# A change to a kernel

A Trainium2 kernel in raw Bass. Each change is traced through the code before it is run; then its result is given, and at the end why.

## The inputs

From the reference program:

~~~python
kernel_name = 'mk_prb_d2_jaxref_r8_37a456'
~~~

The reference program's inputs, by name, type and shape:

~~~text
L0_attn_x: float32 [32, 256, 128]
L0_attn_Wq: float32 [128, 128]
L0_attn_Wk: float32 [128, 128]
L0_attn_Wv: float32 [128, 128]
L0_attn_Wo: float32 [128, 128]
L0_ffn_gate_w: float32 [12, 128]
L0_ffn_expert_bias: float32 [12]
L0_ffn_w1: float32 [8, 256, 128]
L0_ffn_w2: float32 [8, 128, 256]
L1_attn_Wq: float32 [4, 128, 128]
L1_attn_Wk: float32 [4, 128, 128]
L1_attn_Wv: float32 [4, 128, 128]
L1_attn_Wg: float32 [4, 128, 128]
L1_attn_Wo: float32 [4, 128, 128]
L1_attn_W1: float32 [4, 128, 256]
L1_attn_W2: float32 [4, 256, 128]
L1_attn_ln_scale: float32 [128]
L1_attn_ln_bias: float32 [128]
L1_attn_gn_scale: float32 [4, 128]
L1_attn_gn_bias: float32 [4, 128]
L1_ffn_gate_w: float32 [8, 128]
L1_ffn_w_up: float32 [8, 384, 128]
L1_ffn_w_down: float32 [8, 128, 192]
L1_ffn_sg_gate: float32 [192, 128]
L1_ffn_sg_up: float32 [192, 128]
L1_ffn_sg_down: float32 [128, 192]
~~~

## The kernel

This version passes the check below. Parts that the changes do not touch are left out, as marked.

~~~python
from contextlib import ExitStack
import numpy as np
import concourse.bass as bass
from concourse import mybir
P = 128
F32 = mybir.dt.float32
F32R = mybir.dt.float32r
BF16 = mybir.dt.bfloat16
I32 = mybir.dt.int32
U32 = mybir.dt.uint32
ALU = mybir.AluOpType
ACT = mybir.ActivationFunctionType
AX = mybir.AxisListType
T = 256
NB = 2
TOK = NB * T
NT = TOK // P
D = 128
H0, DH0 = 16, 8
H1, DH1, L1 = 8, 16, 4
HG, HR = 4, 32
RM, RS = 24, 26
SPLITS = [("k", 0), ("k", 1), ("q", 0), ("q", 1), ("k", 2), ("k", 3), ("q", 2), ("q", 3)]
SPLIT_BANK = [0, 2, 1, 3] * 2
E0, EALL0 = 8, 12
E1 = 8
BLK = 384
EPS = 1e-5
BIG = -1e30
EARLY = 5
HEAD_LAYER = 1
HEAD_STEPS = 9
BODY_STEPS = 57
class Sig:
    def __init__(self, sem, per_pass):
        self.sem, self.per_pass = sem, per_pass
    def at(self, it, n):
        return it * self.per_pass + n
def shape_constants():
    def bf16_bits(t):
        return (t.view(np.uint32) >> 16).astype(np.uint16)
# ... lines 42 to 51 left out
    def factors(high, low, scale=1.0):
        hi, lo = np.isin(row, high), np.isin(row, low)
        return (np.stack([hi * 1.0 - lo, lo * 1.0], 1) * scale).astype(f)
# ... lines 55 to 78 left out
    c["iota"] = np.tile(np.arange(16, dtype=f)[None, None], (P, NT, 1)).reshape(P, NT * 16)
# ... lines 80 to 89 left out
def program(nc, x, out, w):
    passes = x.shape[0] // TOK
    with ExitStack() as ctx:
        def sb(name, shape, dt=F32):
            return ctx.enter_context(nc.sbuf_tensor(name, shape, dt))
        sigs = {}
        def sig(name, per_pass):
            sigs[name] = Sig(ctx.enter_context(nc.semaphore(name)), per_pass)
            return sigs[name]
        W = {n: sb("s_" + n, list(a.shape), a.dtype) for n, a in w.items()}
# ... lines 100 to 124 left out
        Kg = sb("Kg", [P, 2, TOK])
        with nc.sbuf_tensor("Kr", [P, H0, TOK], F32R) as Kr:
# ... lines 127 to 129 left out
        mx = sb("mx", [P, NB, 2, H0, 1])
        NPR = 8
        Pr = sb("Pr", [P, NPR, BLK])
        Osb = sb("Osb", [P, 4, TOK])
        On = sb("On", [P, 4, TOK])
        rc = sb("rc", [P, T])
        th = sb("th", [P, 2, TOK])
        hf = sb("hf", [P, 4, TOK])
        x1 = sb("x1", [P, NT, D])
        X = sb("X", [P, NT, D])
# ... lines 140 to 145 left out
        Z = Osb[:, 2:4]
# ... lines 147 to 150 left out
        bank = [ctx.enter_context(nc.psum_tensor(f"bank{i}", [P, 512], F32)) for i in range(8)]
        weights_in = ctx.enter_context(nc.semaphore("weights_in"))
        set_up = ctx.enter_context(nc.semaphore("set_up"))
        fold_ps = ctx.enter_context(nc.semaphore("fold_ps"))
# ... lines 155 to 171 left out
        NLN = NB * (1 + 2 * L1)
# ... lines 173 to 180 left out
        gap_ready = sig("gap_ready", 1)
        tanh_ready = sig("tanh_ready", 1)
        kq0_ps = sig("kq0_ps", len(SPLITS))
        high_ready = sig("high_ready", len(SPLITS))
        split_ready = sig("split_ready", len(SPLITS))
        v_ps = sig("v_ps", 1)
        k_ready = sig("k_ready", H0)
        v_ready = sig("v_ready", 1)
        NP1 = 12
        rows_ps = sig("rows_ps", NB * NP1)
        rows_max = sig("rows_max", NB * NP1)
        maxT_ps = sig("maxT_ps", NB)
        max_wide = sig("max_wide", NB)
        max_high = sig("max_high", 2 * NB)
        max_split = sig("max_split", 2 * NB)
        q_shifted = sig("q_shifted", 2 * NB)
        cols_ps = sig("cols_ps", NB * H0)
        exp_ready = sig("exp_ready", NB * H0)
        NG = NB * H0 // 4
# ... lines 200 to 208 left out
        hid_ready = sig("hid_ready", 2 * E0)
# ... lines 210 to 218 left out
        LB = L1 * NB
# ... lines 220 to 229 left out
        KD, KA = 5, 3
# ... lines 231 to 244 left out
        z_weighed = sig("z_weighed", LB)
        z_ready = sig("z_ready", LB)
        wo_ps = sig("wo_ps", LB)
        ffh_ps = sig("ffh_ps", LB)
        gelu_ready = sig("gelu_ready", LB)
        w2_ps = sig("w2_ps", LB)
        mx_wide = Pr[:, 0:3].rearrange("p n c -> p (n c)")[:, 0:2 * H0 * HR]
        pieces = []
        def couple(a, c):
            return [("gate", a, c), ("up", a, c + 1)]
        base = 3 * (E1 // 2)
        for pair in range(E1 // 2):
            if pair == 0:
# ... lines 258 to 270 left out
        def slot(l, s):
            i = sum(len(layer) for layer in plan[:l]) + s
            last = l == L1 - 1 and s == len(plan[l]) - 1
            return pieces[starts[i]:len(pieces) if last else starts[i + 1]]
        def down_blocks(e):
            pair, odd = (e // 2, e % 2)
            a = 3 * pair + odd
            b = 3 * pair + 2 if e < E1 else base + 1
            return [(a, 2 * e), (b, 2 * e + 1)]
        A_bank = [bank[0], bank[2]]
        B_bank = [bank[1], bank[3]]
        late = []
        for e in range(EARLY, E0 - 1):
            late += [("up", e, 0), ("up", e, 1), ("down", e, 0), ("down", e, 1)]
        late = late[:3] + [late[4], late[3], late[5]] + late[6:] if len(late) > 4 else late
        late_at = [-1, -1, 2, 4, 7, 12, 15, 18]
        def late_pieces(n):
            return [piece for piece, at in zip(late, late_at) if at == n]
        def item(n):
            b, i = n // NP1, n % NP1
            g, j = i // 3, i % 3
            return (b, 0, g, HG * g, HG) if j == 0 else (b, 1, g, HG * g + 2 * (j - 1), 2)
        def half(b):
            return slice(b * T, (b + 1) * T)
        def tiles(b):
            return range(2 * b, 2 * b + 2)
        def pair_view(t):
            return t[:, 0:TOK].rearrange("p (q t) -> p q t", q=2)
# ... lines 299 to 303 left out
            def load(p):
                sp.dma_start(x_in[:], x[bass.ds(p * TOK, TOK), :].rearrange("(k p) c -> p k c", p=P)).then_inc(x_loaded.sem, 16)
            def store(p):
                sp.wait_ge(out_ready.sem, out_ready.at(p, 1))
                sp.dma_start(out[bass.ds(p * TOK, TOK), :].rearrange("(k p) c -> p k c", p=P), X[:]).then_inc(stored.sem, 16)
                sp.wait_ge(stored.sem, stored.at(p, 16))
                sp.sem_inc(out_free.sem, 1)
# ... lines 311 to 318 left out
        def _(pe):
            mm = nc.tensor.matmul
            pe.wait_ge(weights_in, 16 * len(w))
            for l in range(L1):
                mm(bank[l][:, 0:P], W["wvT1"][:, l * P:(l + 1) * P], W["centre"][:, :], start=True, stop=True).then_inc(fold_ps, 1)
            pe.wait_ge(set_up, 3)
            def transposes(dst, col, src, tiles):
                for j, k in enumerate(tiles):
                    last = nc.tensor.transpose(dst[:, col + j * P:col + (j + 1) * P], src[:, k, :], W["ident"][:, :])
                return last
            def by_token(dst, lhs, rhs_blocks, tiles, col=0):
                for i, k in enumerate(tiles):
                    n = len(rhs_blocks)
                    for j in range(n):
                        last = mm(dst[:, col + i * P:col + (i + 1) * P], lhs[j][:, k * P:(k + 1) * P], rhs_blocks[j],
                                  start=(j == 0), stop=(j == n - 1))
                return last
            def four_heads(dst, col, values, probs, first, second):
                for r in range(4):
                    mm(dst[32 * r:32 * r + 32, col:col + T], values[r][0], probs[r][:, first:first + T], start=True, stop=False, skip_group_check=True)
                for r in range(4):
                    last = mm(dst[32 * r:32 * r + 32, col + P:col + T], values[r][1], probs[r][:, second:second + P], start=False, stop=True,
                              skip_group_check=True)
                return last
            def up0(p, e, m):
                if e:
                    pe.wait_ge(hid_ready.sem, hid_ready.at(p, 2 * e + m - 1))
                c = (2 * e + m) * P
                mm(bank[4 + m][:, :], W["w1"][:, c:c + P], xnT0[:, :], start=True, stop=True).then_inc(up_ps.sem, 1)
            def down0(p, e, b):
                pe.wait_ge(hid_ready.sem, hid_ready.at(p, 2 * e + 2))
                if e or b:
                    pe.wait_ge(down_added.sem, down_added.at(p, NB * e + b))
                else:
                    pe.wait_ge(logits0_read.sem, logits0_read.at(p, 1))
                by_token(bank[6], [hf[:, 2 * (e % 2) + m] for m in range(2)],
                         [W["w2"][:, (2 * e + m) * P:(2 * e + m + 1) * P] for m in range(2)], tiles(b), b * T).then_inc(down_ps.sem, 1)
# ... lines 356 to 389 left out
                    up0(nxt, a, c)
                else:
                    down0(nxt, a, c)
            def project0(p, parts):
                for j in parts:
                    kind, g = SPLITS[j]
                    if j >= 4:
                        pe.wait_ge(split_ready.sem, split_ready.at(p, j - 3))
                    dst = bank[SPLIT_BANK[j]]
                    if kind == "k":
                        for b in range(NB):
                            mm(dst[:, half(b)], W["pos_rows"][:, :].bitcast(BF16), W["pos"][:, :].bitcast(BF16), start=(b == 0), stop=False,
                               skip_group_check=True)
                    mm(dst[:, :], W["w" + kind][:, g * P:(g + 1) * P], xnT0[:, :], start=(kind == "q"), stop=True,
                       skip_group_check=True).then_inc(kq0_ps.sem, 1)
                if 7 in parts:
                    by_token(bank[7], [xnT0], [W["wv"][:, :]], range(NT)).then_inc(v_ps.sem, 1)
            def first_block(it):
                def run_late(n):
                    for kind, e, c in late_pieces(n):
                        (up0 if kind == "up" else down0)(it, e, c)
                run_late(-1)
                for n in range(NB * NP1):
                    b, t_tile, g, h, cnt = item(n)
                    if n < NP1:
                        pe.wait_ge(k_ready.sem, k_ready.at(it, h + cnt))
                        pe.wait_ge(split_ready.sem, split_ready.at(it, 5 if n == 0 else 7 if g < 3 else 8))
                    if n >= 3:
                        pe.wait_ge(rows_max.sem, rows_max.at(it, n - 2))
                    dst = bank[n % 3][:, :].rearrange("p (h s) -> p h s", h=cnt)
                    width = P * (1 + t_tile)
                    mm(dst, Qg[:, g, b * T + t_tile * P:b * T + (t_tile + 1) * P],
                       Kr[:, h:h + cnt, b * T:b * T + width], start=True, stop=False, skip_group_check=True)
                    mm(dst[:, :, width - P:width], ident_bf, W["mask_q"][:, 0:cnt * P].bitcast(BF16).rearrange("p (h s) -> p h s", h=cnt),
                       start=False, stop=True, skip_group_check=True).then_inc(rows_ps.sem, 1)
                    run_late(n)
                    if n % NP1 == NP1 - 1:
                        pe.wait_ge(max_wide.sem, max_wide.at(it, b + 1))
                        if b == 0:
                            pe.wait_ge(v_ready.sem, v_ready.at(it, 1))
                        else:
                            pe.wait_ge(max_split.sem, max_split.at(it, 2 * b))
                        for g in range(4):
                            for k in range(2):
                                c = (2 * (g % 2) + k) * P
                                last = nc.tensor.transpose(bank[3 if g < 2 else 7][:, c:c + P],
                                                           mx_wide[:, (4 * k + g) * P:(4 * k + g + 1) * P], W["ident"][:, :])
                        last.then_inc(maxT_ps.sem, 1)
                def weigh(G):
                    b, q = G // 4, G % 4
                    pe.wait_ge(exp_ready.sem, exp_ready.at(it, 4 * G + 4))
                    if G == 0:
                        pe.wait_ge(max_split.sem, max_split.at(it, 2 * NB))
                    if b and q % 2 == 0:
                        pe.wait_ge(pv_copied.sem, pv_copied.at(it, 1 + q // 2))
                    heads = range(4 * q, 4 * q + 4)
                    four_heads(bank[3 if q < 2 else 7], (q % 2) * T,
                               [(Vx[:, 2 * b, h, :], Vx[:, 2 * b + 1, h, :]) for h in heads],
                               [Pr[:, h % NPR] for h in heads], P, 0).then_inc(pv_ps.sem, 1)
                def sum_rows(b, dst):
                    pe.wait_ge(pv_copied.sem, pv_copied.at(it, 2 * b + 2))
                    for q in range(4):
                        last = mm(dst[32 * q:32 * q + 32, 0:T], W["sum_rows"][:, :], Osb[:, q, half(b)], start=True, stop=True)
                    last.then_inc(sums_ps.sem, 1)
                def spread(b, banks):
                    pe.wait_ge(sums_inv.sem, sums_inv.at(it, b + 1))
                    for q in range(4):
                        last = mm(banks[q // 2][:, (q % 2) * T:(q % 2 + 1) * T], W["spread"][:, q * P:(q + 1) * P], rc[:, :], start=True, stop=True)
                        if q % 2:
                            last.then_inc(spread_ps.sem, 1)
                def project(b, dst):
                    pe.wait_ge(o_ready.sem, o_ready.at(it, 2 * b + 2))
                    by_token(dst, [On[:, q] for q in range(4)], [W["wo"][:, q * P:(q + 1) * P] for q in range(4)],
                             tiles(b)).then_inc(y0_ps.sem, 1)
                for G in range(NG):
                    for h in range(4 * (G % 4), 4 * (G % 4) + 4):
                        b = G // 4
                        n = b * H0 + h
                        dst = bank[n % 3]
                        if n >= 3:
                            pe.wait_ge(exp_ready.sem, exp_ready.at(it, n - 2))
                        if n % H0 == 0:
                            pe.wait_ge(q_shifted.sem, q_shifted.at(it, 2 * b + 2))
                        for j in range(2):
                            k0 = b * T + (1 - j) * P
                            mm(dst[:, j * T:(j + 1) * T], Kr[:, h, k0:k0 + P], Qg[:, h // HG, half(b)],
                               start=(j == 0), stop=False, skip_group_check=True)
                        mm(dst[:, P:P + T], ident_bf, W["mask_k"][:, :].bitcast(BF16), start=False, stop=True,
                           skip_group_check=True).then_inc(cols_ps.sem, 1)
                    if G:
                        weigh(G - 1)
                    if G == 1:
                        run_late(NB * NP1)
                    if G == 5:
                        sum_rows(0, bank[4])
                    if G == 6:
                        pe.wait_ge(down_added.sem, down_added.at(it, NB * (E0 - 1)))
                        spread(0, [bank[5], bank[6]])
                    if G == 7:
# ... lines 489 to 498 left out
            def second_block(it, nxt):
                def turn_input(b):
                    pe.wait_ge(xn_ready.sem, xn_ready.at(it, b + 1))
                    transposes(bank[7 - b], 0, xn, tiles(b)).then_inc(xnT_ps.sem, 1)
                def fill(l, s):
                    for piece in slot(l, s):
                        run(piece, it, nxt)
                turn_input(0)
                for l in range(L1):
                    def turn(which, b, dst):
                        n = (2 * l + which) * NB + b + 1
                        pe.wait_ge(ln_ready.sem, ln_ready.at(it, n))
                        transposes(dst, 0, xh, tiles(b)).then_inc(lnT_ps.sem, 1)
# ... lines 512 to 525 left out
                    def gates(b):
                        m = NB * l + b
                        pe.wait_ge(q1_rot.sem, q1_rot.at(it, m + 1))
                        for q in range(2):
                            last = mm(A_bank[b][:, q * T:(q + 1) * T], W["wg1"][:, (2 * l + q) * P:(2 * l + q + 1) * P], hT[:, half(b)], start=True, stop=True)
                        last.then_inc(g_ps.sem, 1)
# ... lines 532 to 544 left out
                    def retain(b, q):
                        m = NB * l + b
                        pe.wait_ge(att_ready.sem, att_ready.at(it, m * H1 + 4 * q + 4))
                        heads = range(4 * q, 4 * q + 4)
                        four_heads(A_bank[b], q * T, [(Vr[:, 2 * b, h, :], Vr[:, 2 * b + 1, h, :]) for h in heads],
                                   [Pr[:, h] for h in heads], 0, T).then_inc(ret_ps.sem, 1)
                    def variances(b):
                        m = NB * l + b
                        pe.wait_ge(ret_copied.sem, ret_copied.at(it, m + 1))
                        for k in range(2):
                            for q in range(2):
                                c = (2 * k + q) * 4
                                last = mm(B_bank[b][:, c:c + 4], sq[:, q, (2 * b + k) * P:(2 * b + k + 1) * P], W["mean_sq"][:, :], start=True, stop=True)
                        last.then_inc(var_ps.sem, 1)
                    def spread_roots(b):
                        m = NB * l + b
                        pe.wait_ge(roots_wide.sem, roots_wide.at(it, m + 1))
                        for q in range(2):
                            for k in range(2):
                                last = nc.tensor.transpose(B_bank[b][:, (2 * q + k) * P:(2 * q + k + 1) * P],
                                                           rsx[:, b, (2 * k + q) * 4:(2 * k + q) * 4 + 4, :].rearrange("p r c -> p (r c)"),
                                                           W["ident"][:, :])
                        last.then_inc(rootsT_ps.sem, 1)
                    def out_project(b):
                        m = NB * l + b
                        pe.wait_ge(z_ready.sem, z_ready.at(it, m + 1))
                        by_token(A_bank[b], [Z[:, q] for q in range(2)],
                                 [W["wo1"][:, (2 * l + q) * P:(2 * l + q + 1) * P] for q in range(2)], tiles(b)).then_inc(wo_ps.sem, 1)
                    def hidden(b):
                        pe.wait_ge(lnT_ready.sem, lnT_ready.at(it, (2 * l + 1) * NB + b + 1))
                        for j in range(2):
                            last = mm(A_bank[b][:, j * T:(j + 1) * T], W["w11"][:, (2 * l + j) * P:(2 * l + j + 1) * P], hT[:, half(b)], start=True, stop=True)
                        last.then_inc(ffh_ps.sem, 1)
                    def last_product(b):
                        pe.wait_ge(gelu_ready.sem, gelu_ready.at(it, NB * l + b + 1))
                        by_token(B_bank[b], [Hh[:, j] for j in range(2)],
                                 [W["w21"][:, (2 * l + j) * P:(2 * l + j + 1) * P] for j in range(2)], tiles(b)).then_inc(w2_ps.sem, 1)
# ... lines 582 to 645 left out
        def _(act):
            A = nc.scalar.activation
            act.wait_ge(weights_in, 16 * len(w))
            act.wait_ge(fold_ps, L1)
            for l in range(L1):
                last = A(wv_c[:, l * P:(l + 1) * P], bank[l][:, 0:P], ACT.Copy)
            last.then_inc(set_up, 1)
            def silu0(p, e, m):
                act.wait_ge(up_ps.sem, up_ps.at(p, 2 * e + m + 1))
                A(hf[:, 2 * (e % 2) + m], bank[4 + m][:, :], ACT.Silu).then_inc(hid_ready.sem, 1)
            def run(piece, p, nxt):
                kind, a, c = piece
                if kind == "gate":
                    act.wait_ge(gate1_ps.sem, gate1_ps.at(p, a + 1))
                    if a >= 2:
                        act.wait_ge(hid1_ready.sem, hid1_ready.at(p, a - 1))
                    A(th[:, a % 2], bank[4][:, :], ACT.Silu).then_inc(silu1_ready.sem, 1)
                elif nxt is None:
                    return
                elif kind == "turn0":
                    act.wait_ge(xnT0_ps.sem, xnT0_ps.at(nxt, 1))
                    A(xnT0[:, :], bank[6][:, :], ACT.Copy).then_inc(xnT0_ready.sem, 1)
                elif kind == "up0":
                    silu0(nxt, a, c)
                    if a == 0 and c == 1:
                        act.wait_ge(gap0_ready.sem, gap0_ready.at(nxt, 1))
                        A(gth[:, :], gd[:, :], ACT.Tanh, scale=0.5).then_inc(tanh0_ready.sem, 1)
            def first_block(it):
                for j in range(len(SPLITS)):
                    kind, g = SPLITS[j]
                    act.wait_ge(kq0_ps.sem, kq0_ps.at(it, j + 1))
                    if j >= 2:
                        act.wait_ge(split_ready.sem, split_ready.at(it, j - 1))
                    bias = W["bias_q"][:, g:g + 1] if kind == "q" else W["bias_k"][:, 0:1]
                    A(th[:, j % 2].bitcast(F32R), bank[SPLIT_BANK[j]][:, :], ACT.Identity, bias=bias,
                      scale=W["split_" + kind][:, 0:1]).then_inc(high_ready.sem, 1)
                act.wait_ge(v_ps.sem, v_ps.at(it, 1))
                A(Vx[:, :, :, 0:DH0], bank[7][:, :].rearrange("p (k h d) -> p k h d", k=NT, h=H0), ACT.Copy).then_inc(v_ready.sem, 1)
                def silu_late(parts):
                    for n in parts:
                        for kind, e, c in late_pieces(n):
                            if kind == "up":
                                silu0(it, e, c)
                def max_highs(b):
                    act.wait_ge(maxT_ps.sem, maxT_ps.at(it, b + 1))
                    for j in range(2):
                        if b == 0:
                            act.wait_ge(split_ready.sem, split_ready.at(it, 7 + j))
                        else:
                            act.wait_ge(q_shifted.sem, q_shifted.at(it, j + 1))
                        A(th[:, j].bitcast(F32R), bank[3 + 4 * j][:, :], ACT.Copy, scale=W["split_m"][:, 0:1]).then_inc(max_high.sem, 1)
                silu_late(range(-1, NP1))
                max_highs(0)
                silu_late(range(NP1, NB * NP1))
                max_highs(1)
                def copy_o(i):
                    act.wait_ge(pv_ps.sem, pv_ps.at(it, 2 * i + 2))
                    b, q = i // 2, 2 * (i % 2)
                    A(Osb[:, q:q + 2, half(b)], pair_view(bank[3 if q == 0 else 7]), ACT.Copy).then_inc(pv_copied.sem, 1)
                for G in range(NG):
                    for n in range(4 * G, 4 * G + 4):
                        act.wait_ge(cols_ps.sem, cols_ps.at(it, n + 1))
                        if n % 4 == 0 and n >= NPR:
                            act.wait_ge(pv_ps.sem, pv_ps.at(it, G - 1))
                        A(Pr[:, n % NPR], bank[n % 3][:, P:P + BLK], ACT.Exp).then_inc(exp_ready.sem, 1)
                    if G in (2, 4, 6):
                        copy_o(G // 2 - 1)
                copy_o(3)
                for m in range(2):
                    silu0(it, E0 - 1, m)
            def second_block(it, nxt):
                def turned_input(b):
                    act.wait_ge(xnT_ps.sem, xnT_ps.at(it, b + 1))
                    A(xnT[:, half(b)], bank[7 - b][:, 0:T], ACT.Copy).then_inc(xnT_ready.sem, 1)
                def fill(l, s):
                    for piece in slot(l, s):
                        run(piece, it, nxt)
                turned_input(0)
                for l in range(L1):
                    def turned(which, b, src):
                        act.wait_ge(lnT_ps.sem, lnT_ps.at(it, (2 * l + which) * NB + b + 1))
                        A(hT[:, half(b)], src[:, 0:T], ACT.Identity, bias=W["ln_b"][:, 0:1], scale=W["ln_s"][:, 0:1]).then_inc(lnT_ready.sem, 1)
                    def values(b):
                        act.wait_ge(v1_ps.sem, v1_ps.at(it, NB * l + b + 1))
                        A(Vr[:, 2 * b:2 * b + 2, :, 0:DH1], bank[7][:, 0:T].rearrange("p (k h d) -> p k h d", k=2, h=H1), ACT.Copy).then_inc(v1_ready.sem, 1)
                    def mask_keys(b):
                        act.wait_ge(k1_sum.sem, k1_sum.at(it, NB * l + b + 1))
                        for h in range(KD, H1):
                            A(Km[:, h, half(b)], Kh[:, half(b)], ACT.Copy, scale=W["head_mask"][:, h:h + 1]).then_inc(k1_act.sem, 1)
                    def gates(b):
                        act.wait_ge(g_ps.sem, g_ps.at(it, NB * l + b + 1))
                        A(Gs[:, :, half(b)], pair_view(A_bank[b]), ACT.Silu).then_inc(g_ready.sem, 1)
                    def scale_gates(b):
                        m = NB * l + b
                        act.wait_ge(g_ready.sem, g_ready.at(it, m + 1))
                        act.wait_ge(q1_ready.sem, q1_ready.at(it, m + 1))
                        act.wait_ge(k1_sum.sem, k1_sum.at(it, m + 1))
                        for j, name in enumerate(("gn_s", "gn_b")):
                            for q in range(2):
                                c = 2 * l + q
                                last = A(qr[:, b, j, q * T:(q + 1) * T], Gs[:, q, half(b)], ACT.Copy, scale=W[name][:, c:c + 1])
                        last.then_inc(g_scaled.sem, 1)
                    def retained(b):
                        act.wait_ge(ret_ps.sem, ret_ps.at(it, 2 * (NB * l + b) + 2))
                        A(sq[:, :, half(b)], pair_view(A_bank[b]), ACT.Square)
                        A(Osb[:, 0:2, half(b)], pair_view(A_bank[b]), ACT.Copy).then_inc(ret_copied.sem, 1)
                    def gelu(b):
                        act.wait_ge(ffh_ps.sem, ffh_ps.at(it, NB * l + b + 1))
                        A(Hh[:, :, half(b)], pair_view(A_bank[b]), ACT.Gelu_apprx_tanh).then_inc(gelu_ready.sem, 1)
                    turned(0, 0, A_bank[0])
# ... lines 756 to 770 left out
                    if l == 0:
                        act.wait_ge(gap_ready.sem, gap_ready.at(it, 1))
                        A(gth[:, :], gd[:, :], ACT.Tanh, scale=0.5).then_inc(tanh_ready.sem, 1)
                    fill(l, 4)
                    retained(0)
# ... lines 776 to 795 left out
        def _(pool):
            G = nc.gpsimd
# ... lines 798 to 800 left out
            G.memset(Vx[:, :, :, DH0:DH0 + 1], 1.0).then_inc(set_up, 1)
            pool.wait_ge(weights_in, 16 * len(w))
            def head_roots(p):
                for b in range(NB):
                    k = slice(2 * b, 2 * b + 2)
                    pool.wait_ge(stats0.sem, stats0.at(p, b + 1))
                    G.tensor_tensor(ln_v0[:, k, 0], mv0[:, k, 1], W["eps"][:, 0:2], ALU.add).then_inc(eps0.sem, 1)
                    pool.wait_ge(eps0.sem, eps0.at(p, b + 1))
                    G.tensor_tensor(ln_r0[:, k, 0], ln_v0[:, k, 0], W["minus_half"][:, 0:2], ALU.pow).then_inc(root0.sem, 1)
            def roots(it, n, b):
                k = slice(2 * b, 2 * b + 2)
                pool.wait_ge(ln_stats.sem, ln_stats.at(it, n + 1))
                G.tensor_tensor(ln_v[:, k, 0], mv[:, k, 1], W["eps"][:, 0:2], ALU.add).then_inc(ln_eps.sem, 1)
                pool.wait_ge(ln_eps.sem, ln_eps.at(it, n + 1))
                G.tensor_tensor(ln_r[:, k, 0], ln_v[:, k, 0], W["minus_half"][:, 0:2], ALU.pow).then_inc(ln_root.sem, 1)
            def one_pass(it, nxt):
                for b in range(NB):
                    for j in range(2):
                        pool.wait_ge(max_split.sem, max_split.at(it, 2 * b + j + 1))
                        q = Qg[:, 2 * j:2 * j + 2, half(b)]
                        G.tensor_tensor(q, q, pair_view(th[:, j]).bitcast(F32R), ALU.add).then_inc(q_shifted.sem, 1)
# ... lines 822 to 842 left out
        def _(dve):
            V = nc.vector
# ... lines 845 to 847 left out
            def head_link(p, ins):
                steps[0] += 1
                ins.then_inc(head_step.sem, 1)
                dve.wait_ge(head_step.sem, head_step.at(p, steps[0]))
            def body_link(p, ins):
                steps[1] += 1
                ins.then_inc(body_step.sem, 1)
                dve.wait_ge(body_step.sem, body_step.at(p, steps[1]))
            def settle():
                V.memset(settled[:, :], 0.0)
            def statistics(link, p, b, src, st, mv):
                for k in tiles(b):
                    last = V.bn_stats(st[:, k], src[:, k])
                link(p, last)
                settle()
                for k in tiles(b):
                    last = V.bn_aggr(mv[:, k], st[:, k])
                return last
            def scaled(b, src, dst, mv, ln_r):
                for k in tiles(b):
                    last = V.tensor_scalar(dst[:, k], src[:, k], mv[:, k, 0:1], ln_r[:, k], ALU.subtract, ALU.mult)
                return last
# ... lines 870 to 884 left out
            def weights_of_experts(link, p, n, dst):
                V.tensor_scalar(gw[:, 0], gth[:, :], 0.5, 0.5, ALU.mult, ALU.add)
                link(p, V.tensor_scalar(gw[:, 1], gth[:, :], -0.5, 0.5, ALU.mult, ALU.add))
                for j in range(2):
                    last = V.tensor_tensor(ge[:, j, :, 0:n], ge[:, j, :, 0:n], gw[:, j].unsqueeze(2).to_broadcast([P, NT, n]), ALU.mult)
                link(p, last)
                link(p, V.tensor_tensor(dst[:, :, 0:n], ge[:, 0, :, 0:n], ge[:, 1, :, 0:n], ALU.add))
            def logits_of(n):
                return bank[6][:, 0:NT * 16].rearrange("p (k e) -> p k e", k=NT)[:, :, 0:n]
            def add0(p, e, b, dst):
                dve.wait_ge(down_ps.sem, down_ps.at(p, NB * e + b + 1))
                if e:
                    dve.wait_ge(down_added.sem, down_added.at(p, NB * e + b - 1))
                for k in tiles(b):
                    last = V.scalar_tensor_tensor(dst[:, k], bank[6][:, k * P:(k + 1) * P], comb0[:, k, e:e + 1], acc[:, k], ALU.mult, ALU.add)
                last.then_inc(down_added.sem, 1)
            def head_statistics(p):
                dve.wait_ge(x_loaded.sem, x_loaded.at(p, 16))
                steps[0] = 0
                for b in range(NB):
                    statistics(head_link, p, b, x_in, st0, mv0).then_inc(stats0.sem, 1)
            def head_normalise(p):
                for b in range(NB):
                    dve.wait_ge(stats0.sem, stats0.at(p, b + 1))
                    dve.wait_ge(root0.sem, root0.at(p, b + 1))
                    last = scaled(b, x_in, xn0, mv0, ln_r0)
                last.then_inc(xn0_ready.sem, 1)
            def run(piece, p, nxt):
                kind, a, c = piece
                if kind == "up":
                    dve.wait_ge(silu1_ready.sem, silu1_ready.at(p, a + 1))
                    dve.wait_ge(up1_ps.sem, up1_ps.at(p, a + 1))
                    V.tensor_tensor(hf[:, a % 4], th[:, a % 2], bank[5][:, :], ALU.mult).then_inc(hid1_ready.sem, 1)
                elif kind == "down":
                    dve.wait_ge(down1_ps.sem, down1_ps.at(p, NB * a + c + 1))
# ... lines 920 to 943 left out
            def by_half(t, b):
                return t[:, 2 * b:2 * b + 2].rearrange("p k c -> p (k c)")
            def stats(it, n, b, src):
                statistics(body_link, it, b, src, st, mv).then_inc(ln_stats.sem, 1)
            def normalise(it, n, b, src, dst, ready):
                dve.wait_ge(ln_stats.sem, ln_stats.at(it, n + 1))
                dve.wait_ge(ln_root.sem, ln_root.at(it, n + 1))
                scaled(b, src, dst, mv, ln_r).then_inc(ready.sem, 1)
            def first_block(it):
                steps[1] = 0
                for j in range(len(SPLITS)):
                    kind, g = SPLITS[j]
                    dst = Kg[:, g % 2].bitcast(F32R) if kind == "k" else Qg[:, g]
                    dve.wait_ge(high_ready.sem, high_ready.at(it, j + 1))
                    V.scalar_tensor_tensor(dst, bank[SPLIT_BANK[j]][:, :], W["split_" + kind][:, 1:2],
                                           th[:, j % 2].bitcast(F32R), ALU.mult, ALU.add).then_inc(split_ready.sem, 1)
                    if kind == "k":
                        dve.wait_ge(split_ready.sem, split_ready.at(it, j + 1))
                        for h in range(g * HG, (g + 1) * HG):
                            V.tensor_scalar(Kr[:, h], dst, W["head_mask0"][:, h % HG:h % HG + 1], None,
                                            ALU.mult).then_inc(k_ready.sem, 1)
                def add_late(n):
                    for kind, e, c in late_pieces(n):
                        if kind == "down":
                            add0(it, e, c, acc)
                def split_max(b):
                    for j in range(2):
                        dve.wait_ge(max_high.sem, max_high.at(it, 2 * b + j + 1))
                        V.scalar_tensor_tensor(th[:, j].bitcast(F32R), bank[3 + 4 * j][:, :], W["split_m"][:, 1:2],
                                               th[:, j].bitcast(F32R), ALU.mult, ALU.add).then_inc(max_split.sem, 1)
                add_late(-1)
                for n in range(NB * NP1):
                    b, k, g, h, cnt = item(n)
                    dve.wait_ge(rows_ps.sem, rows_ps.at(it, n + 1))
                    V.tensor_reduce(mx[:, b, k, h:h + cnt], bank[n % 3][:, :].rearrange("p (h s) -> p h s", h=cnt),
                                    AX.X, ALU.max).then_inc(rows_max.sem, 1)
                    if n % NP1 == NP1 - 1:
                        dve.wait_ge(rows_max.sem, rows_max.at(it, n + 1))
                        if b:
                            dve.wait_ge(maxT_ps.sem, maxT_ps.at(it, b))
                        V.tensor_copy(mx_wide.rearrange("p (h r) -> p h r", r=HR), mx[:, b].rearrange("p k h r -> p (k h) r").to_broadcast([P, 2 * H0, HR])).then_inc(max_wide.sem, 1)
                    if n:
                        add_late(n - 1)
                    if n == NP1 + 2:
                        split_max(0)
                add_late(NB * NP1 - 1)
                split_max(1)
                add_late(NB * NP1)
                def invert_sums(b, src):
                    dve.wait_ge(sums_ps.sem, sums_ps.at(it, b + 1))
                    V.reciprocal(rc[:, :], src[:, 0:T]).then_inc(sums_inv.sem, 1)
                def divide(b, banks):
                    for j in range(2):
                        dve.wait_ge(spread_ps.sem, spread_ps.at(it, 2 * b + j + 1))
                        V.tensor_tensor(On[:, 2 * j:2 * j + 2, half(b)], Osb[:, 2 * j:2 * j + 2, half(b)], pair_view(banks[j]), ALU.mult).then_inc(o_ready.sem, 1)
                invert_sums(0, bank[4])
                divide(0, [bank[5], bank[6]])
                dve.wait_ge(y0_ps.sem, y0_ps.at(it, 1))
                dve.wait_ge(down_added.sem, down_added.at(it, NB * (E0 - 1)))
                V.tensor_tensor(by_half(acc, 0), by_half(acc, 0), bank[4][:, 0:T], ALU.add).then_inc(y0_added.sem, 1)
                invert_sums(1, bank[0])
                dve.wait_ge(y0_added.sem, y0_added.at(it, 1))
                add0(it, E0 - 1, 0, x1)
                dve.wait_ge(down_added.sem, down_added.at(it, NB * E0 - 1))
                stats(it, 0, 0, x1)
                divide(1, [bank[1], bank[2]])
# ... lines 1010 to 1014 left out
                dve.wait_ge(y0_ps.sem, y0_ps.at(it, 2))
                dve.wait_ge(down_added.sem, down_added.at(it, NB * E0))
                body_link(it, V.tensor_tensor(by_half(x1, 1), by_half(acc, 1), bank[3][:, 0:T], ALU.add))
                stats(it, 2, 1, x1)
# ... lines 1019 to 1022 left out
            def second_block(it, nxt):
                def fill(l, s):
                    for piece in slot(l, s):
                        run(piece, it, nxt)
                for l in range(L1):
                    def rotate(b):
                        m = NB * l + b
                        dve.wait_ge(kk_ps.sem, kk_ps.at(it, m + 1))
                        body_link(it, V.tensor_tensor(qr[:, b, 1], B_bank[b][:, :], W["rope"][:, 2 * T:4 * T], ALU.mult))
                        V.tensor_tensor(Kh[:, half(b)], qr[:, b, 1, 0:T], qr[:, b, 1, T:2 * T], ALU.add).then_inc(k1_sum.sem, 1)
                        dve.wait_ge(qq_ps.sem, qq_ps.at(it, m + 1))
                        V.tensor_tensor(qr[:, b, 0], A_bank[b][:, :], W["rope"][:, 0:2 * T], ALU.mult).then_inc(q1_rot.sem, 1)
                        dve.wait_ge(k1_sum.sem, k1_sum.at(it, m + 1))
                        for h in range(KD):
                            V.tensor_scalar(Km[:, h, half(b)], Kh[:, half(b)], W["head_mask"][:, h:h + 1], None, ALU.mult).then_inc(k1_dve.sem, 1)
                    def causal(b, heads):
                        for h in heads:
                            n = (NB * l + b) * H1 + h
                            dve.wait_ge(att_ps.sem, att_ps.at(it, n + 1))
                            if b and h % 4 == 0:
                                dve.wait_ge(ret_ps.sem, ret_ps.at(it, 2 * NB * l + h // 4 + 1))
                            src = B_bank[b] if h % 2 == 0 else bank[7]
                            V.tensor_tensor(Pr[:, h], src[:, 0:BLK], W["causal"][:, :], ALU.mult).then_inc(att_ready.sem, 1)
                    def read_variances(b):
                        m = NB * l + b
                        dve.wait_ge(var_ps.sem, var_ps.at(it, m + 1))
                        V.tensor_scalar(rv[:, b], B_bank[b][:, 0:16], EPS, None, ALU.add).then_inc(var_read.sem, 1)
                    def widen_roots(b):
                        m = NB * l + b
                        dve.wait_ge(var_root.sem, var_root.at(it, m + 1))
                        V.tensor_copy(rsx[:, b], rr[:, b].unsqueeze(2).to_broadcast([P, 16, 32])).then_inc(roots_wide.sem, 1)
                    def weigh_gates(b):
                        m = NB * l + b
                        dve.wait_ge(g_scaled.sem, g_scaled.at(it, m + 1))
                        dve.wait_ge(ret_copied.sem, ret_copied.at(it, m + 1))
                        V.tensor_tensor(Z[:, :, half(b)], Osb[:, 0:2, half(b)], pair_view(qr[:, b, 0]), ALU.mult).then_inc(z_weighed.sem, 1)
                    def group_norm(b):
                        m = NB * l + b
                        dve.wait_ge(z_weighed.sem, z_weighed.at(it, m + 1))
                        dve.wait_ge(rootsT_ps.sem, rootsT_ps.at(it, m + 1))
                        body_link(it, V.tensor_tensor(Z[:, :, half(b)], Z[:, :, half(b)], pair_view(B_bank[b]), ALU.mult))
                        V.tensor_tensor(Z[:, :, half(b)], Z[:, :, half(b)], pair_view(qr[:, b, 1]), ALU.add).then_inc(z_ready.sem, 1)
                    def add_retention(b):
                        dve.wait_ge(wo_ps.sem, wo_ps.at(it, NB * l + b + 1))
                        body_link(it, V.tensor_tensor(by_half(Yr, b), by_half(xn if l == 0 else X, b), A_bank[b][:, 0:T], ALU.add))
                        stats(it, NB * (2 + 2 * l) + b, b, Yr)
                    def add_ffn(b):
                        if l == 0 and b == 0:
                            dve.wait_ge(out_free.sem, out_free.at(it, 1))
                        dve.wait_ge(w2_ps.sem, w2_ps.at(it, NB * l + b + 1))
                        body_link(it, V.tensor_tensor(by_half(X, b), by_half(Yr, b), B_bank[b][:, 0:T], ALU.add))
                        if l + 1 < L1:
                            stats(it, NB * (3 + 2 * l) + b, b, X)
# ... lines 1076 to 1141 left out
    def z(*s):
        return np.zeros(s, f)
# ... lines 1144 to 1178 left out
    up, half = a["L1_ffn_w_up"], 192
# ... lines 1180 to 1197 left out
def kernel(**inputs):
# ... lines 1199 to 1205 left out
    w = {n: nc.dram_tensor("w_" + n, v.shape, mybir.dt.from_np(v.dtype), kind="ExternalInput").ap() for n, v in arrays.items()}
    x = np.ascontiguousarray(a["L0_attn_x"].reshape(-1, D))
    x_dram = nc.dram_tensor("x", x.shape, F32, kind="ExternalInput").ap()
    out = nc.dram_tensor("out", x.shape, F32, kind="ExternalOutput").ap()
# ... lines 1210 to 1215 left out
~~~

## The check

Each version is built for the chip and then run in the instruction-level simulator with its race detector on. The run must end, and the outputs must be finite and agree with the reference within bounds. A version can fail by a data race, a semaphore race, a deadlock, NaN or inf, wrong values, a read of memory that it has not written, or a refusal by the build. The simulator fills memory that was never written with NaN and refuses most reads of bytes that still belong to an earlier tile. The race detector takes semaphore waits and drains, with what follows from them, as order. Queue order serves between TensorE's matmuls and transposes, except in the row-tile case below; on another engine it does not order a compute instruction's write after an earlier compute instruction's read, whatever the distance. It also counts as data races, when nothing orders them, two engines on one PSUM bank and 32-partition quadrant, reads included; two matmuls from different row tiles of one tiling mode into one bank and quadrant; and two Pool instructions in which different Q7 cores both read or both write the same 16 partitions, the cores being counted from each operand's start partition. A wait on an engine's compute instruction covers its earlier compute instructions. Most reads of SBUF or PSUM bytes last written under another tensor's name are refused, padding included.

## Change 1, to the kernel above

~~~diff
--- before.py
+++ after.py
@@ -184,7 +184,8 @@
         high_ready = sig("high_ready", len(SPLITS))
         split_ready = sig("split_ready", len(SPLITS))
         v_ps = sig("v_ps", 1)
-        k_ready = sig("k_ready", H0)
+        k_ready = sig("k_ready", H0 - 4)
+        k_ready_act = sig("k_ready_act", 4)
         v_ready = sig("v_ready", 1)
         NP1 = 12
         rows_ps = sig("rows_ps", NB * NP1)
@@ -248,7 +249,8 @@
         ffh_ps = sig("ffh_ps", LB)
         gelu_ready = sig("gelu_ready", LB)
         w2_ps = sig("w2_ps", LB)
-        mx_wide = Pr[:, 0:3].rearrange("p n c -> p (n c)")[:, 0:2 * H0 * HR]
+        mx_wide = [On[:, 2 * b:2 * b + 2].rearrange("p n c -> p (n c)") for b in range(NB)]
+        MAX_BANK = [(3, 7), (4, 5)]
         pieces = []
         def couple(a, c):
             return [("gate", a, c), ("up", a, c + 1)]
@@ -283,7 +285,7 @@
         for e in range(EARLY, E0 - 1):
             late += [("up", e, 0), ("up", e, 1), ("down", e, 0), ("down", e, 1)]
         late = late[:3] + [late[4], late[3], late[5]] + late[6:] if len(late) > 4 else late
-        late_at = [-1, -1, 2, 4, 7, 12, 15, 18]
+        late_at = [-2, -2, -1, 2, 5, 10, 14, 18]
         def late_pieces(n):
             return [piece for piece, at in zip(late, late_at) if at == n]
         def item(n):
@@ -393,6 +395,9 @@
             def project0(p, parts):
                 for j in parts:
                     kind, g = SPLITS[j]
+                    if j == 4:
+                        for what, e, c in late_pieces(-2):
+                            up0(p, e, c)
                     if j >= 4:
                         pe.wait_ge(split_ready.sem, split_ready.at(p, j - 3))
                     dst = bank[SPLIT_BANK[j]]
@@ -408,11 +413,25 @@
                 def run_late(n):
                     for kind, e, c in late_pieces(n):
                         (up0 if kind == "up" else down0)(it, e, c)
+                def turn_maxima(b):
+                    pe.wait_ge(max_wide.sem, max_wide.at(it, b + 1))
+                    if b == 0:
+                        pe.wait_ge(v_ready.sem, v_ready.at(it, 1))
+                        pe.wait_ge(split_ready.sem, split_ready.at(it, len(SPLITS)))
+                    else:
+                        pe.wait_ge(hid_ready.sem, hid_ready.at(it, 2 * (E0 - 1)))
+                    for g in range(4):
+                        for k in range(2):
+                            c = (2 * (g % 2) + k) * P
+                            last = nc.tensor.transpose(bank[MAX_BANK[b][g // 2]][:, c:c + P],
+                                                       mx_wide[b][:, (4 * k + g) * P:(4 * k + g + 1) * P], W["ident"][:, :])
+                    last.then_inc(maxT_ps.sem, 1)
                 run_late(-1)
                 for n in range(NB * NP1):
                     b, t_tile, g, h, cnt = item(n)
                     if n < NP1:
-                        pe.wait_ge(k_ready.sem, k_ready.at(it, h + cnt))
+                        pe.wait_ge(k_ready.sem, k_ready.at(it, (HG - 1) * (g + 1)))
+                        pe.wait_ge(k_ready_act.sem, k_ready_act.at(it, g + 1))
                         pe.wait_ge(split_ready.sem, split_ready.at(it, 5 if n == 0 else 7 if g < 3 else 8))
                     if n >= 3:
                         pe.wait_ge(rows_max.sem, rows_max.at(it, n - 2))
@@ -423,23 +442,13 @@
                     mm(dst[:, :, width - P:width], ident_bf, W["mask_q"][:, 0:cnt * P].bitcast(BF16).rearrange("p (h s) -> p h s", h=cnt),
                        start=False, stop=True, skip_group_check=True).then_inc(rows_ps.sem, 1)
                     run_late(n)
-                    if n % NP1 == NP1 - 1:
-                        pe.wait_ge(max_wide.sem, max_wide.at(it, b + 1))
-                        if b == 0:
-                            pe.wait_ge(v_ready.sem, v_ready.at(it, 1))
-                        else:
-                            pe.wait_ge(max_split.sem, max_split.at(it, 2 * b))
-                        for g in range(4):
-                            for k in range(2):
-                                c = (2 * (g % 2) + k) * P
-                                last = nc.tensor.transpose(bank[3 if g < 2 else 7][:, c:c + P],
-                                                           mx_wide[:, (4 * k + g) * P:(4 * k + g + 1) * P], W["ident"][:, :])
-                        last.then_inc(maxT_ps.sem, 1)
+                    if n == NP1 + 1:
+                        turn_maxima(0)
                 def weigh(G):
                     b, q = G // 4, G % 4
                     pe.wait_ge(exp_ready.sem, exp_ready.at(it, 4 * G + 4))
                     if G == 0:
-                        pe.wait_ge(max_split.sem, max_split.at(it, 2 * NB))
+                        pe.wait_ge(max_split.sem, max_split.at(it, 2))
                     if b and q % 2 == 0:
                         pe.wait_ge(pv_copied.sem, pv_copied.at(it, 1 + q // 2))
                     heads = range(4 * q, 4 * q + 4)
@@ -468,6 +477,8 @@
                         dst = bank[n % 3]
                         if n >= 3:
                             pe.wait_ge(exp_ready.sem, exp_ready.at(it, n - 2))
+                        else:
+                            pe.wait_ge(rows_max.sem, rows_max.at(it, NB * NP1 - 2 + n))
                         if n % H0 == 0:
                             pe.wait_ge(q_shifted.sem, q_shifted.at(it, 2 * b + 2))
                         for j in range(2):
@@ -476,7 +487,9 @@
                                start=(j == 0), stop=False, skip_group_check=True)
                         mm(dst[:, P:P + T], ident_bf, W["mask_k"][:, :].bitcast(BF16), start=False, stop=True,
                            skip_group_check=True).then_inc(cols_ps.sem, 1)
-                    if G:
+                    if G == 0:
+                        turn_maxima(1)
+                    else:
                         weigh(G - 1)
                     if G == 1:
                         run_late(NB * NP1)
@@ -671,21 +684,28 @@
                         act.wait_ge(gap0_ready.sem, gap0_ready.at(nxt, 1))
                         A(gth[:, :], gd[:, :], ACT.Tanh, scale=0.5).then_inc(tanh0_ready.sem, 1)
             def first_block(it):
+                def silu_late(parts):
+                    for n in parts:
+                        for kind, e, c in late_pieces(n):
+                            if kind == "up":
+                                silu0(it, e, c)
                 for j in range(len(SPLITS)):
                     kind, g = SPLITS[j]
+                    if j == 4:
+                        silu_late([-2])
                     act.wait_ge(kq0_ps.sem, kq0_ps.at(it, j + 1))
                     if j >= 2:
                         act.wait_ge(split_ready.sem, split_ready.at(it, j - 1))
                     bias = W["bias_q"][:, g:g + 1] if kind == "q" else W["bias_k"][:, 0:1]
                     A(th[:, j % 2].bitcast(F32R), bank[SPLIT_BANK[j]][:, :], ACT.Identity, bias=bias,
                       scale=W["split_" + kind][:, 0:1]).then_inc(high_ready.sem, 1)
+                    if j in (2, 3, 6, 7):
+                        act.wait_ge(split_ready.sem, split_ready.at(it, j - 1))
+                        g = SPLITS[j - 2][1]
+                        A(Kr[:, HG * g + HG - 1], Kg[:, g % 2].bitcast(F32R), ACT.Copy,
+                          scale=W["head_mask0"][:, HG - 1:HG]).then_inc(k_ready_act.sem, 1)
                 act.wait_ge(v_ps.sem, v_ps.at(it, 1))
                 A(Vx[:, :, :, 0:DH0], bank[7][:, :].rearrange("p (k h d) -> p k h d", k=NT, h=H0), ACT.Copy).then_inc(v_ready.sem, 1)
-                def silu_late(parts):
-                    for n in parts:
-                        for kind, e, c in late_pieces(n):
-                            if kind == "up":
-                                silu0(it, e, c)
                 def max_highs(b):
                     act.wait_ge(maxT_ps.sem, maxT_ps.at(it, b + 1))
                     for j in range(2):
@@ -693,11 +713,10 @@
                             act.wait_ge(split_ready.sem, split_ready.at(it, 7 + j))
                         else:
                             act.wait_ge(q_shifted.sem, q_shifted.at(it, j + 1))
-                        A(th[:, j].bitcast(F32R), bank[3 + 4 * j][:, :], ACT.Copy, scale=W["split_m"][:, 0:1]).then_inc(max_high.sem, 1)
-                silu_late(range(-1, NP1))
+                        A(th[:, j].bitcast(F32R), bank[MAX_BANK[b][j]][:, :], ACT.Copy, scale=W["split_m"][:, 0:1]).then_inc(max_high.sem, 1)
+                silu_late(range(-1, NP1 + 1 + 1))
                 max_highs(0)
-                silu_late(range(NP1, NB * NP1))
-                max_highs(1)
+                silu_late(range(NP1 + 1 + 1, NB * NP1))
                 def copy_o(i):
                     act.wait_ge(pv_ps.sem, pv_ps.at(it, 2 * i + 2))
                     b, q = i // 2, 2 * (i % 2)
@@ -708,6 +727,8 @@
                         if n % 4 == 0 and n >= NPR:
                             act.wait_ge(pv_ps.sem, pv_ps.at(it, G - 1))
                         A(Pr[:, n % NPR], bank[n % 3][:, P:P + BLK], ACT.Exp).then_inc(exp_ready.sem, 1)
+                    if G == 0:
+                        max_highs(1)
                     if G in (2, 4, 6):
                         copy_o(G // 2 - 1)
                 copy_o(3)
@@ -955,11 +976,13 @@
                     kind, g = SPLITS[j]
                     dst = Kg[:, g % 2].bitcast(F32R) if kind == "k" else Qg[:, g]
                     dve.wait_ge(high_ready.sem, high_ready.at(it, j + 1))
+                    if kind == "k" and g >= 2:
+                        dve.wait_ge(k_ready_act.sem, k_ready_act.at(it, g - 1))
                     V.scalar_tensor_tensor(dst, bank[SPLIT_BANK[j]][:, :], W["split_" + kind][:, 1:2],
                                            th[:, j % 2].bitcast(F32R), ALU.mult, ALU.add).then_inc(split_ready.sem, 1)
                     if kind == "k":
                         dve.wait_ge(split_ready.sem, split_ready.at(it, j + 1))
-                        for h in range(g * HG, (g + 1) * HG):
+                        for h in range(g * HG, (g + 1) * HG - 1):
                             V.tensor_scalar(Kr[:, h], dst, W["head_mask0"][:, h % HG:h % HG + 1], None,
                                             ALU.mult).then_inc(k_ready.sem, 1)
                 def add_late(n):
@@ -969,7 +992,7 @@
                 def split_max(b):
                     for j in range(2):
                         dve.wait_ge(max_high.sem, max_high.at(it, 2 * b + j + 1))
-                        V.scalar_tensor_tensor(th[:, j].bitcast(F32R), bank[3 + 4 * j][:, :], W["split_m"][:, 1:2],
+                        V.scalar_tensor_tensor(th[:, j].bitcast(F32R), bank[MAX_BANK[b][j]][:, :], W["split_m"][:, 1:2],
                                                th[:, j].bitcast(F32R), ALU.mult, ALU.add).then_inc(max_split.sem, 1)
                 add_late(-1)
                 for n in range(NB * NP1):
@@ -979,12 +1002,10 @@
                                     AX.X, ALU.max).then_inc(rows_max.sem, 1)
                     if n % NP1 == NP1 - 1:
                         dve.wait_ge(rows_max.sem, rows_max.at(it, n + 1))
-                        if b:
-                            dve.wait_ge(maxT_ps.sem, maxT_ps.at(it, b))
-                        V.tensor_copy(mx_wide.rearrange("p (h r) -> p h r", r=HR), mx[:, b].rearrange("p k h r -> p (k h) r").to_broadcast([P, 2 * H0, HR])).then_inc(max_wide.sem, 1)
+                        V.tensor_copy(mx_wide[b].rearrange("p (h r) -> p h r", r=HR), mx[:, b].rearrange("p k h r -> p (k h) r").to_broadcast([P, 2 * H0, HR])).then_inc(max_wide.sem, 1)
                     if n:
                         add_late(n - 1)
-                    if n == NP1 + 2:
+                    if n == NP1 + 1 + 3:
                         split_max(0)
                 add_late(NB * NP1 - 1)
                 split_max(1)
~~~

### Trace

1. Hunks in order.
 - Signals: `k_ready` drops to 12 per pass; `k_ready_act` (4) is new.
 - `mx_wide` moves from `Pr[:, 0:3]` to two halves of `On`; `MAX_BANK` is (3,7), (4,5).
 - `late_at` shifts, with a new place -2.
 - `project0` issues the -2 up products before j = 4 (banks 4, 5).
 - PE `first_block`: `turn_maxima(0)` after n = 13, new k waits, removed maxima block.
 - `weigh(0)` waits for `max_split` 2 instead of 4. The first three column products wait on `rows_max`. `turn_maxima(1)` follows column group 0.
 - ACT: `silu_late([-2])` at j = 4, four Kr heads, and `max_highs(1)` after the exps of G = 0.
 - DVE: a wait on `k_ready_act`, three heads per group, a new `mx_wide`, and `split_max(0)` at n = 16.

2. k counts. DVE increments `k_ready` for `range(g*HG, (g+1)*HG-1)`: 3 × 4 = 12, equal to `H0 - 4`. PE waits `(HG-1)*(g+1)` = 3, 6, 9, 12. ACT increments `k_ready_act` at j = 2, 3, 6, 7, giving 1 to 4 for g = 0, 1, 2, 3, heads 3, 7, 11, 15. PE waits `g + 1`. Every head has one writer and a covered reader; column products follow on the same PE queue.

3. Does ACT read the right Kg? At j = 2 it waits `split_ready` 1 (k0); j = 3: 2 (k1); j = 6: 5 (k2); j = 7: 6 (k3). `SPLITS[j-2]` gives exactly these. DVE overwrites Kg[:, 0] at j = 4 only after `k_ready_act` 1, and Kg[:, 1] at j = 5 after 2. ACT reaches those increments needing only kq0_ps 3 and 4 and splits 1 and 2, so no cycle forms. For the next pass, DVE's j = 0 waits on `high_ready` from a later ACT instruction, which covers the old Kg reads.

4. Can DVE's own overwrite of Kg race with its tensor_scalar reads? At j = 4, `high_ready` 5 follows ACT's wait on `split_ready` 3, whose DVE instruction follows the j = 0 masks. At j = 5, `split_ready` 4 does the same for j = 1. Ordered.

5. Kr was opened in a `with` that closes, so its bytes are shared with other tensors. Could ACT's first write at j = 2 hit a live reader of the last pass? Its wait on `split_ready` 1 follows all of DVE's second block, including `add_ffn`'s last `w2_ps` wait, so PE's reads of the last layer are covered transitively. The operand is legal: a Copy with a per-partition scale from SBUF, F32R to F32R, with `head_mask0` column 3.

6. `On` as maxima buffer. On[:, 2b:2b+2] is 2 × 512 = 1024 columns, and 2·16·32 = 1024. The DVE write at n = 11 follows last pass's DVE wait on `y0_ps` 2, covering PE's reads of On. The other half is written at n = 23. PE reads it in `turn_maxima(1)`; `divide(0)` writes On only after `spread_ps`, a later PE instruction. Any On views in the lines left out (140 to 150) cannot be seen; second-block readers on PE would be covered by `w2_ps`.

7. The removed `maxT_ps` wait guarded reuse of one buffer. With two disjoint halves, nothing needs it. Pr no longer holds maxima, so ACT's exp for n = 0 meets only old PE reads, covered by `cols_ps` 1.

8. Late pieces. The list is up(5,0), up(5,1), down(5,0), up(6,0), down(5,1), up(6,1), down(6,0), down(6,1), at -2, -2, -1, 2, 5, 10, 14, 18. up(5,0) waits hid_ready 10, up(5,1) waits 11, produced by ACT's `silu_late([-2])` after its j = 3. PE has issued j = 0 to 3 without new waits, so ACT gets there. up(6,0) waits 12, up(6,1) waits 13. down(5,0) needs hid_ready 12 and down_added 10; down(5,1) needs 11, added by `add_late(-1)`. down(6,0) needs down_added 12, added at DVE's n = 6; down(6,1) needs 13, added at n = 15, and PE's n = 18 needs only rows_max 16. No cycle.

9. Moving up(5,·) before PE's `split_ready` 1 wait: do banks 4 and 5 or hf[:, 2:4] still have readers? `hid_ready` 10 covers silu of expert 4, the last early user. down0(3) must precede on PE; the piece order and the calls of `project0` are partly left out, so this rests on unseen lines. No printed line shows a breach.

10. `turn_maxima(0)`: banks 3 and 7. Split j = 7 used bank 3, closed by `split_ready` 8; v used bank 7, closed by `v_ready`. max_wide 1 comes from DVE's n = 11, and PE's n = 13 needs rows_max 11. DVE waits in `split_max(0)` at n = 16 for ACT, whose silu work needs PE up to n = 10 and maxT_ps after n = 13. PE gets past n = 13 without DVE's n = 16. Finite.

11. Column products n = 0, 1, 2 wait rows_max 22, 23, 24. Last row items in banks 0, 1, 2 are 21, 22, 23, so each bank is free exactly. q_shifted 2 comes from Pool after max_split 2, before DVE's tail.

12. `turn_maxima(1)`: banks 4 and 5. Their readers are silus through expert 6; hid_ready 14 closes both. ACT's G = 0 exps need cols_ps 1 to 4; n = 3 needs exp_ready 1. Then ACT waits maxT_ps 2, which PE issues without any further exp. `max_highs(1)` also waits q_shifted 1 and 2, so th is free of Pool's reads. ACT's read of bank 4 precedes DVE's through max_high 3; ACT then reads bank 5, a different bank.

13. Next writer of bank 4: `sum_rows(0, bank[4])` at G = 5. At n = 16 PE waited q_shifted 4, which follows max_split 4, hence both ACT and DVE reads. `run_late(24)` holds no piece. Banks 5 and 6 at G = 6 come later still.

14. `weigh(0)` writes bank 3 after max_split 2: DVE's reads of banks 3 and 7 are finished and b = 1 no longer uses them. Pool's shift of Qg half(1) follows maxT_ps 2, behind all row products in PE order, while G = 0 to 3 columns read only half(0). Vx was covered by the v_ready wait in `turn_maxima(0)`.

15. Weighing: counts, banks and buffers agree, and the values computed are unchanged. The riskiest access is the transposes into banks 4 and 5 beside the expert silus, closed by `hid_ready.at(it, 2 * (E0 - 1))`; next is ACT's write of Kr, closed by `split_ready` 1. The residual doubt lies in the unseen calls of `project0`. The forecast is a pass.

Verdict before the run: it passes the check (chance of passing: 80 in 100).

### Result

The version passed the check.

## Why change 1 passed

A near version failed with a data race:

~~~text
PsumBankConflict: PSUM bank conflict (core 0): PE WRITE(bank0) and the earlier DVE READ(bank0) both use PSUM bank 0, partitions 0-31, and nothing orders them: the earlier instruction is DVE instruction #112 and engine PE is only synchronized with DVE instructions through #111.
Prior Instruction I-5101 : DVE TensorReduce wait:S[rows_ps]>=R[DVE_tmp_5098] out=[dt.float32@mx_set+44:[[64, 128], [1, 4]]] in=[dt.float32@bank0_set:[[512, 128], [128, 4], [1, 128]]] op=AluOpType.max axis=AxisListType.X  update:S[rows_max]++1
[cut]
~~~

From that version to this one:

~~~diff
--- before.py
+++ after.py
@@ -478,4 +478,6 @@
                         if n >= 3:
                             pe.wait_ge(exp_ready.sem, exp_ready.at(it, n - 2))
+                        else:
+                            pe.wait_ge(rows_max.sem, rows_max.at(it, NB * NP1 - 2 + n))
                         if n % H0 == 0:
                             pe.wait_ge(q_shifted.sem, q_shifted.at(it, 2 * b + 2))
~~~

The easiest place to break is the reuse of banks 0, 1 and 2 by the first column products. Before the change, PE waited `max_wide` at 2 before them, for the second half's maxima, and DVE's copy behind it follows `rows_max` 24. The change moves that wait into `turn_maxima(1)`, after column group 0.

What remains is too early. The last row item, n = 23, waited `rows_max` 21. `q_shifted` 2 leads back to `max_split` 2, which DVE issues at n = 16. Neither covers the reduces of items 21, 22 and 23.

The added line `pe.wait_ge(rows_max.sem, rows_max.at(it, NB * NP1 - 2 + n))` waits 22, 23 and 24, one for each bank. The near version lacks it. Its message names a DVE `TensorReduce` of bank 0 into `mx_set+44` with four heads. That is item 21: 32 for b = 1 plus h = 12, and 21 % 3 = 0. PE was synchronized only through the instruction before it.

The check's text and the message give the deciding rule: a TensorE write and a VectorE read in one bank and quadrant need an order. The Trainium skill's PSUM page states the same hazard for the chip. The near version on a chip: not run.

The trace in hindsight. The forecast was right. Step 11 decided it, with `rows_max` 22, 23, 24 against items 21, 22, 23, though step 15 ranked other accesses as riskier.

Step 8 is false in "up(5,0) waits hid_ready 10", "up(5,1) waits 11, produced by ACT's `silu_late([-2])`", and in 12 and 13 for expert 6. `2 * e + m - 1` gives 9, 10, 11 and 12, and 9 and 10 are expert 4's silus.

Step 9 repeats the 10; up(5,0) waits 9, which covers the bank 4 silu.

Step 7's "meets only old PE reads" is false: DVE's `causal` also wrote `Pr[:, h]`.

Steps 6 and 9 leaned on left-out lines (other `On` views, calls of `project0`). The pass settles both doubts for the simulator.

To carry over. When a block with its waits moves later on the PE queue, recount which reads of each reused PSUM bank the remaining waits still cover before the first write that now precedes the block.
